# Layer-norm statistics of the later token groups moved from per-group slices of large buffers into one fixed small set, with the ordering for its reuse

A Trainium2 kernel in raw Bass, reviewed for correctness before it was run.

## The reference

~~~python
import numpy as np
import jax
import jax.numpy as jnp
def _softmax(x, axis=-1):
    return jax.nn.softmax(x, axis=axis)
def _gelu(x):
    return jax.nn.gelu(x, approximate=True)
def _silu(x):
    return jax.nn.silu(x)
def _sigmoid(x):
    return jax.nn.sigmoid(x)
def _layernorm(x, axis=-1, eps=1e-05):
    m = jnp.mean(x, axis=axis, keepdims=True)
    v = jnp.var(x, axis=axis, keepdims=True)
    return (x - m) / jnp.sqrt(v + eps)
def _scatter_add(tgt, idx, src, axis=0):
    return tgt.at[idx].add(src)
def _segment_sum(src, seg, n):
    return jax.ops.segment_sum(src, seg, n)
kernel_name = 'mk_prb_d1_jaxref_r4_0e6463'
def setup_inputs(seed: int=0):
    np.random.seed(seed)
    _w = jnp.asarray
    def _L0_attn_setup():
        import jax, jax.numpy as jnp
        import numpy as np
        EMBED_DIM = 256
        NUM_HEADS = 16
        HEAD_DIM = EMBED_DIM // NUM_HEADS
        ROPE_BASE = 10000.0
        def _rope(t):
            hd = t.shape[-1]
            half = hd // 2
            S = t.shape[2]
            inv_freq = 1.0 / ROPE_BASE ** (jnp.arange(half, dtype=jnp.float32) / half)
            ang = jnp.arange(S, dtype=jnp.float32)[:, None] * inv_freq[None, :]
            cos, sin = (jnp.cos(ang), jnp.sin(ang))
            t1, t2 = (t[..., :half], t[..., half:])
            return jnp.concatenate([t1 * cos - t2 * sin, t1 * sin + t2 * cos], axis=-1)
        def _attention_mc(x, Wq, Wk, Wv, Wo):
            B, S, D = x.shape
            H, hd = (NUM_HEADS, HEAD_DIM)
            q = (x @ Wq.T).reshape(B, S, H, hd).transpose(0, 2, 1, 3)
            k = (x @ Wk.T).reshape(B, S, H, hd).transpose(0, 2, 1, 3)
            v = (x @ Wv.T).reshape(B, S, H, hd).transpose(0, 2, 1, 3)
            q = _rope(q)
            k = _rope(k)
            scale = 1.0 / jnp.sqrt(jnp.float32(hd))
            scores = jnp.einsum('bhqd,bhkd->bhqk', q, k) * scale
            causal = jnp.tril(jnp.ones((S, S), dtype=bool))
            scores = jnp.where(causal, scores, jnp.finfo(scores.dtype).min)
            attn = jax.nn.softmax(scores, axis=-1)
            out = jnp.einsum('bhqk,bhkd->bhqd', attn, v)
            out = out.transpose(0, 2, 1, 3).reshape(B, S, D)
            return out @ Wo.T
        key = jax.random.key(seed)
        ks = jax.random.split(key, 5)
        B, S, D = (2, 512, EMBED_DIM)
        bound = 1.0 / np.sqrt(D)
        x = jax.random.normal(ks[0], (B, S, D), dtype=jnp.float32)
        Wq = jax.random.uniform(ks[1], (D, D), dtype=jnp.float32, minval=-bound, maxval=bound)
        Wk = jax.random.uniform(ks[2], (D, D), dtype=jnp.float32, minval=-bound, maxval=bound)
        Wv = jax.random.uniform(ks[3], (D, D), dtype=jnp.float32, minval=-bound, maxval=bound)
        Wo = jax.random.uniform(ks[4], (D, D), dtype=jnp.float32, minval=-bound, maxval=bound)
        return {'x': x, 'Wq': Wq, 'Wk': Wk, 'Wv': Wv, 'Wo': Wo}
    _L0_attn_in = _L0_attn_setup()
    def _L0_ffn_setup():
        import jax, jax.numpy as jnp
        import numpy as np
        BLOCK = 16
        _GRID = jnp.array([0.0, 0.5, 1.0, 1.5, 2.0, 3.0, 4.0, 6.0], dtype=jnp.float32)
        _MID = jnp.array([0.25, 0.75, 1.25, 1.75, 2.5, 3.5, 5.0], dtype=jnp.float32)
        def fp4_quant_dequant(x):
            shape = x.shape
            xb = x.reshape(shape[:-1] + (shape[-1] // BLOCK, BLOCK))
            scale = jnp.max(jnp.abs(xb), axis=-1, keepdims=True) / 6.0
            scale = jnp.maximum(scale, jnp.float32(1e-12))
            xn = xb / scale
            idx = jnp.searchsorted(_MID, jnp.abs(xn))
            q = _GRID[idx] * jnp.sign(xn) * scale
            return q.reshape(shape)
        def fp4_linear(x, w):
            xq = fp4_quant_dequant(x)
            wq = fp4_quant_dequant(w)
            return jnp.einsum('bsk,nk->bsn', xq, wq)
        key = jax.random.key(seed)
        k1, k2, k3, k4 = jax.random.split(key, 4)
        H, I = (256, 704)
        x = jax.random.normal(k1, (4, 1024, H), dtype=jnp.float32)
        w_gate = jax.random.normal(k2, (I, H), dtype=jnp.float32) * 0.02
        w_up = jax.random.normal(k3, (I, H), dtype=jnp.float32) * 0.02
        w_down = jax.random.normal(k4, (H, I), dtype=jnp.float32) * 0.02
        return {'x': x, 'w_gate': w_gate, 'w_up': w_up, 'w_down': w_down}
    _L0_ffn_in = _L0_ffn_setup()
    _d = {'L0_attn_x': _L0_attn_in['x'], 'L0_attn_Wq': _L0_attn_in['Wq'], 'L0_attn_Wk': _L0_attn_in['Wk'], 'L0_attn_Wv': _L0_attn_in['Wv'], 'L0_attn_Wo': _L0_attn_in['Wo'], 'L0_ffn_w_gate': _L0_ffn_in['w_gate'], 'L0_ffn_w_up': _L0_ffn_in['w_up'], 'L0_ffn_w_down': _L0_ffn_in['w_down']}
    _x0 = _d['L0_attn_x']
    _d['L0_attn_x'] = jax.random.normal(jax.random.fold_in(jax.random.key(seed), 1), (4, 2048, 256), dtype=_x0.dtype)
    del _x0
    return _d
def reference(L0_attn_x, L0_attn_Wq, L0_attn_Wk, L0_attn_Wv, L0_attn_Wo, L0_ffn_w_gate, L0_ffn_w_up, L0_ffn_w_down):
    def _L0_attn_ref(x, Wq, Wk, Wv, Wo):
        import jax, jax.numpy as jnp
        import numpy as np
        EMBED_DIM = 256
        NUM_HEADS = 16
        HEAD_DIM = EMBED_DIM // NUM_HEADS
        ROPE_BASE = 10000.0
        def _rope(t):
            hd = t.shape[-1]
            half = hd // 2
            S = t.shape[2]
            inv_freq = 1.0 / ROPE_BASE ** (jnp.arange(half, dtype=jnp.float32) / half)
            ang = jnp.arange(S, dtype=jnp.float32)[:, None] * inv_freq[None, :]
            cos, sin = (jnp.cos(ang), jnp.sin(ang))
            t1, t2 = (t[..., :half], t[..., half:])
            return jnp.concatenate([t1 * cos - t2 * sin, t1 * sin + t2 * cos], axis=-1)
        def _attention_mc(x, Wq, Wk, Wv, Wo):
            B, S, D = x.shape
            H, hd = (NUM_HEADS, HEAD_DIM)
            q = (x @ Wq.T).reshape(B, S, H, hd).transpose(0, 2, 1, 3)
            k = (x @ Wk.T).reshape(B, S, H, hd).transpose(0, 2, 1, 3)
            v = (x @ Wv.T).reshape(B, S, H, hd).transpose(0, 2, 1, 3)
            q = _rope(q)
            k = _rope(k)
            scale = 1.0 / jnp.sqrt(jnp.float32(hd))
            scores = jnp.einsum('bhqd,bhkd->bhqk', q, k) * scale
            causal = jnp.tril(jnp.ones((S, S), dtype=bool))
            scores = jnp.where(causal, scores, jnp.finfo(scores.dtype).min)
            attn = jax.nn.softmax(scores, axis=-1)
            out = jnp.einsum('bhqk,bhkd->bhqd', attn, v)
            out = out.transpose(0, 2, 1, 3).reshape(B, S, D)
            return out @ Wo.T
        return _attention_mc(x, Wq, Wk, Wv, Wo)
    def _L0_ffn_ref(x, w_gate, w_up, w_down):
        import jax, jax.numpy as jnp
        import numpy as np
        BLOCK = 16
        _GRID = jnp.array([0.0, 0.5, 1.0, 1.5, 2.0, 3.0, 4.0, 6.0], dtype=jnp.float32)
        _MID = jnp.array([0.25, 0.75, 1.25, 1.75, 2.5, 3.5, 5.0], dtype=jnp.float32)
        def fp4_quant_dequant(x):
            shape = x.shape
            xb = x.reshape(shape[:-1] + (shape[-1] // BLOCK, BLOCK))
            scale = jnp.max(jnp.abs(xb), axis=-1, keepdims=True) / 6.0
            scale = jnp.maximum(scale, jnp.float32(1e-12))
            xn = xb / scale
            idx = jnp.searchsorted(_MID, jnp.abs(xn))
            q = _GRID[idx] * jnp.sign(xn) * scale
            return q.reshape(shape)
        def fp4_linear(x, w):
            xq = fp4_quant_dequant(x)
            wq = fp4_quant_dequant(w)
            return jnp.einsum('bsk,nk->bsn', xq, wq)
        gate = fp4_linear(x, w_gate)
        y = fp4_linear(x, w_up)
        h = jax.nn.silu(gate) * y
        return fp4_linear(h, w_down)
    x = L0_attn_x
    xn = _layernorm(x, axis=-1)
    x = x + _L0_attn_ref(xn, L0_attn_Wq, L0_attn_Wk, L0_attn_Wv, L0_attn_Wo) + _L0_ffn_ref(xn, L0_ffn_w_gate, L0_ffn_w_up, L0_ffn_w_down)
    return x
_drawn_inputs = setup_inputs
def setup_inputs(seed=0):
    import zlib
    import numpy as np
    out = dict(_drawn_inputs(seed))
    spreads = {}
    factors = {'L0_attn_Wq': 7.254, 'L0_attn_Wk': 6.983}
    for name, (base, spread) in spreads.items():
        noise = np.random.default_rng([zlib.crc32(name.encode()), seed]).standard_normal(out[name].shape)
        drawn = base * np.exp(spread * noise) if base else spread * noise
        out[name] = jnp.asarray(drawn.astype(out[name].dtype))
    for name, factor in factors.items():
        out[name] = (out[name] * factor).astype(out[name].dtype)
    return out
~~~

## The kernel before

This version passed the check below.

Parts that the change does not touch are left out, as marked.

~~~python
from contextlib import ExitStack
import numpy as np
import concourse.bass as bass
from concourse import mybir
from concourse.bass import ds
ALU = mybir.AluOpType
ACT = mybir.ActivationFunctionType
F32 = mybir.dt.float32
I32 = mybir.dt.int32
BF16 = mybir.dt.bfloat16
AX = mybir.AxisListType
P = 128
BATCH, SEQ, DIM, HEADS, INNER = 4, 2048, 256, 16, 704
HEAD = DIM // HEADS
KT = DIM // P
GROUP = 512
GT = GROUP // P
TILES = BATCH * SEQ // P
GROUPS = BATCH * SEQ // GROUP
HG = 4
HGS = HEADS // HG
GU = 2 * INNER
IT = -(-INNER // P)
FP4_BLOCK = 16
FP4_DOWN = 1.0 - 2.0 ** -21
LN_EPS = 1e-5
MASK = -3.0e38
PARTS = 3
TERMS = PARTS * (PARTS + 1) // 2
ROWS = TERMS * HEAD
ROWS_M = ROWS + PARTS
VW = 2 * HEAD
QB = SEQ // GROUP
KB = SEQ // P
ITERS = HGS * BATCH
LEAD = 0.52
ONE_PAIR = float(np.array([0x3F803F80], np.uint32).view(np.float32)[0])
WEIGH_AT, WEIGH_STEPS = 3, 2
ORDER = ("stssttsststtssttsstsssstsststsststsssrtststststststostssstststssttststststsststssttsstststssstss"
# ... lines 40 to 51 left out
def loop(nc, eng, count):
    return nc.Fori(0, count, engines=[eng.engine], hint_back_edge=True)
def await_on(sp, passed, sem, value):
    sp.wait_ge(sem, value)
    sp.sem_inc(passed, 1)
MAGIC = 2.0 ** 22
def fp4_scaled(nc, link, src, amax, nscale, inv, scaled, between=None):
# ... lines 59 to 65 left out
    return nc.vector.scalar_tensor_tensor(out=scaled.rearrange("p (n b) -> p n b", b=FP4_BLOCK), in0=blocks,
                                          scalar=-FP4_DOWN, in1=inv.unsqueeze(2).broadcast_to(shape),
                                          op0=ALU.mult, op1=ALU.mult)
def fp4_rounded(nc, link, scaled, magic, nscale, out, between=None):
    shape = [out.shape[0], out.shape[1] // FP4_BLOCK, FP4_BLOCK]
    link(nc.vector.scalar_tensor_tensor(out=scaled, in0=magic, scalar=1.25 * MAGIC, in1=scaled,
                                        op0=ALU.max, op1=ALU.add))
    link(nc.vector.scalar_tensor_tensor(out=scaled, in0=magic, scalar=1.25 * MAGIC, in1=scaled,
                                        op0=ALU.max, op1=ALU.subtract))
    if between is not None:
        between()
    return nc.vector.tensor_tensor(out.rearrange("p (n b) -> p n b", b=FP4_BLOCK),
                                   scaled.rearrange("p (n b) -> p n b", b=FP4_BLOCK),
                                   nscale.unsqueeze(2).broadcast_to(shape), ALU.mult)
FP4_LINKS = 5
def norm_ffn_qkv(nc, d, x_all, woT, identf):
    with ExitStack() as ctx:
        def sb(name, shape, dtype=F32):
            return ctx.enter_context(nc.sbuf_tensor(name, shape, dtype))
        def sem(name):
            return ctx.enter_context(nc.semaphore(name))
        gu = ctx.enter_context(nc.psum_tensor("gu", [P, 2, 3 * 512], F32))
        misc = ctx.enter_context(nc.psum_tensor("misc", [P, 2, 512], F32))
        wqkvT = sb("wqkvT_sb", [P, KT, 3 * DIM])
        wguT = sb("wguT", [P, KT, GU])
        wdT = sb("wdT", [P, IT, DIM])
        stats = sb("stats", [P, TILES, 6])
        mean = sb("mean", [P, TILES])
        std = sb("std", [P, TILES])
        var = sb("var", [P, TILES])
        rstd = sb("rstd", [P, TILES])
        nmr = sb("nmr", [P, TILES])
        xn = sb("xn", [P, GT, DIM])
        xq = sb("xq", [P, GT, DIM])
        xT = sb("xT", [P, 2 * KT, GROUP])
        silu = sb("silu", [P, 2, INNER])
        hid = sb("hid", [P, INNER])
        hq = sb("hq", [P, 2, IT * P])
        hT = sb("hT", [P, 2, IT, P])
        amax = sb("amax", [P, 6 * DIM // FP4_BLOCK])
        scale = sb("scale", [P, 6 * DIM // FP4_BLOCK])
        inv = sb("inv", [P, 6 * DIM // FP4_BLOCK])
        nscale = sb("nscale", [P, 2, INNER // FP4_BLOCK])
        scaled = sb("scaled", [P, 2, INNER])
        magic = sb("magic", [P, 2, INNER])
        raw = sb("raw", [P, 4, GROUP])
        turned = sb("turned", [P, 4, GROUP])
        cs = sb("cs", [P, 2, GROUP])
        parts = sb("parts", [P, PARTS, 4, GROUP], BF16)
        vt = sb("vt", [P, HGS, GT, HG, VW])
        wd_raw = sb("wd_raw", [P, KT, INNER])
# ... lines 117 to 163 left out
        GU_ROWS = slice(0, 5), slice(5, GU // P)
        HALF, HALVES = GT // 2, 2
        QUANTISED = GT + HALVES
        ahead = [("x", 0), ("x", 1)] + [("qk", f) for f in range(4)]
        lead = [(*job, 0) for job in ahead] + [("v", 0, 0), ("xq", 0, 0), ("xq", 1, 0)] + [("wd", i, 0) for i in (0, 2, 4, 5)]
        BEFORE_XQ = lead.index(("xq", 0, 0))
# ... lines 170 to 179 left out
        LEAD = len(lead)
        job_no = {None: numbered(lead), True: numbered(jobs(True)), False: numbered(jobs(False))}
        BANK_JOBS = len(job_no[True]) // 2
# ... lines 183 to 206 left out
        def _(sp):
            xr = d["x"].rearrange("(t p) k -> p t k", p=P)
            wr = d["w_gu"].rearrange("(r p) k -> p r k", p=P)
            sp.dma_start(x_all[:, 0:GT, :], xr[:, 0:GT, :]).then_inc(x_first, 16)
            for n, rows in enumerate(GU_ROWS):
                sp.dma_start(wgu_raw[:, rows, :], wr[:, rows, :]).then_inc(gu_loaded[n], 16)
            sp.dma_start(wd_raw[:], d["w_down"].rearrange("(r p) k -> p r k", p=P)).then_inc(w_loaded, 16)
            def angles(g):
                sp.dma_start(cs[:, 0, :], d["cos"][:, ds(g * GROUP, GROUP)]).then_inc(cs_loaded, 16)
                sp.dma_start(cs[:, 1, :], d["sin"][:, ds(g * GROUP, GROUP)]).then_inc(cs_loaded, 16)
            def store_part(g, p):
                for f in range(4):
# ... lines 219 to 223 left out
            def group(g, more):
                if more:
                    await_on(sp, sp_passed, turned_ready, g + 2)
                    angles(g + 1)
                await_on(sp, sp_passed, part1_ready, g + 1)
                store_part(g, 0)
                for t in range(1, GT):
                    wait_taken(sp, g, more, ("v", t, 0))
                    sp.sem_inc(sp_passed, 1)
                sp.dma_start(d["vscr"][:, ds(g, 1)].rearrange("h g p c -> p (h g) c"),
                             vt[:].rearrange("p h t a b -> p h (t a b)")).then_inc(v_stored, 16)
                await_on(sp, sp_passed, part2_ready, g + 1)
                store_part(g, 1)
                await_on(sp, sp_passed, part3_ready, g + 2)
                store_part(g, 2)
            angles(0)
            for g in range(1, GROUPS):
                sp.dma_start(x_all[:, g * GT:(g + 1) * GT, :], xr[:, g * GT:(g + 1) * GT, :]).then_inc(x_loaded, 16)
            sp.dma_start(woT[:], d["woT"].rearrange("(t p) n -> p t n", p=P)).then_inc(wo_loaded, 16)
            with sp.Fori(0, GROUPS - 1) as g:
                group(g, True)
            group(GROUPS - 1, False)
            await_on(sp, sp_passed, parts_stored, GROUPS * PARTS * 4 * 16 + 1)
            await_on(sp, sp_passed, v_stored, GROUPS * 16 + 1)
            await_on(sp, sp_passed, wo_loaded, 16)
        @block.tensor
        def _(pe):
# ... lines 251 to 254 left out
            def job(g, more, kind, t, ahead):
# ... lines 256 to 269 left out
                if kind == "x":
                    pe.wait_ge(xn_ready, group * GT + HALF * (t + 1))
                elif kind == "xq":
                    pe.wait_ge(xq_ready, group * 2 + t + 1)
# ... lines 274 to 309 left out
            pe.wait_ge(qkv_loaded, 2 * 16)
            for kind, t, ahead in lead[:BEFORE_XQ]:
                job(None, None, kind, t, ahead)
            pe.wait_ge(w_quantised, 2)
            for k in range(KT):
                turn_gate(k)
            for kind, t, ahead in lead[BEFORE_XQ:]:
                job(None, None, kind, t, ahead)
            pe.wait_ge(w_taken, KT)
            pe.wait_ge(pads_set, 2)
            wait_taken(pe, None, None, ("xq", 0, 0))
            with pe.Fori(0, GROUPS - 1) as g:
                for kind, t, ahead in jobs(True):
                    job(g, True, kind, t, ahead)
            for kind, t, ahead in jobs(False):
                job(GROUPS - 1, False, kind, t, ahead)
        @block.scalar
        def _(act):
            def norm(g, t):
                nc.scalar.activation(xn[:, t, :], x_all[:, ds(g * GT + t, 1), :].rearrange("p a b -> p (a b)"),
                                     ACT.Identity, scale=rstd[:, ds(g * GT + t, 1)],
                                     bias=nmr[:, ds(g * GT + t, 1)]).then_inc(xn_ready, 1)
            def deviation(tiles, done):
                act.wait_ge(var_ready, done)
                nc.scalar.activation(std[:, tiles], var[:, tiles], ACT.Sqrt).then_inc(std_ready, 1)
            act.dma_start(identf[:], d["identf"]).then_inc(qkv_loaded, 16)
            act.dma_start(wqkvT[:], d["wqkvT"].rearrange("(t p) n -> p t n", p=P)).then_inc(qkv_loaded, 16)
            deviation(slice(0, GT), 1)
            act.wait_ge(ln_ready, 1)
            for t in range(GT):
                norm(0, t)
            def weight_magnitude(n):
                piece, room, magic_room, _ = weights[n]
                w = piece.shape[1]
                act.wait_ge(w_scaled, n + 1)
                nc.scalar.activation(magic_room[:, 0:w], room[:, 0:w], ACT.Abs, scale=MAGIC).then_inc(w_magic, 1)
            def take_gate(k):
                act.wait_ge(w_turned, k + 1)
                nc.scalar.copy(wguT[:, k, :], gu[:, k, 0:GU]).then_inc(w_taken, 1)
            def take(g, more, kind, t, ahead):
                group = ahead if g is None else g + ahead
                bank = misc[:, bank_use(g, more, (kind, t, ahead))[0], :]
                wait_full(act, g, more, (kind, t, ahead))
                if kind in ("x", "xq"):
                    k0 = 0 if kind == "x" else KT
                    dst = xT[:, k0:k0 + KT, t * HALF * P:(t + 1) * HALF * P]
                    src = bank.rearrange("p (k c) -> p k c", c=HALF * P)
                elif kind == "qk":
                    if t == 0:
# ... lines 359 to 376 left out
            def magnitude(n, par, w):
                act.wait_ge(scaled_ready, n + 1)
                nc.scalar.activation(magic[:, par, 0:w], scaled[:, par, 0:w], ACT.Abs, scale=MAGIC).then_inc(magic_ready, 1)
            def group(g, more):
                def taken(kind, *tiles, ahead=0):
                    for t in tiles:
                        if more or not ahead:
                            take(g, more, kind, t, ahead)
                def norms(*tiles):
                    for u in tiles:
                        if more:
                            norm(g + 1, u)
                def gate(t):
                    act.wait_ge(gu_full, g * GT + t + 1)
                    nc.scalar.activation(silu[:, t % 2, :], gu[:, t % 2, 0:INNER], ACT.Silu).then_inc(silu_ready, 1)
                def magnitude_h(t):
                    magnitude(g * QUANTISED + HALVES + t, t % 2, INNER)
                def magnitude_x(half):
                    if more:
                        magnitude(g * QUANTISED + HALVES + GT + half, half, HALF * DIM)
                if more:
                    act.wait_ge(next_var, g + 1)
                    nc.scalar.activation(std[:, ds((g + 1) * GT, GT)], var[:, ds((g + 1) * GT, GT)], ACT.Sqrt
                                         ).then_inc(next_std, 1)
                gate(0)
                if more:
                    act.wait_ge(next_ln, g + 1)
                norms(0, 1, 2)
                taken("v", 1)
                magnitude_h(0)
                gate(1)
                gate(2)
                taken("h0", 0)
                taken("h1", 0)
                magnitude_h(1)
                act.wait_ge(rope_ready, g + 2)
                act.wait_ge(parts_stored, g * (PARTS * 4 * 16) + 1)
                nc.scalar.copy(parts[:, 0, :, :], raw[:]).then_inc(part1_ready, 1)
                gate(3)
                magnitude_h(2)
                taken("v", 2)
                norms(3)
# ... lines 419 to 449 left out
            take_gate(0)
            magnitude(1, 1, HALF * DIM)
            take_gate(1)
            lead_taken(("xq", 0), ("xq", 1))
            weight_magnitude(2)
            lead_taken(("wd", 0), ("wd", 2), ("wd", 4), ("wd", 5))
            with act.Fori(0, GROUPS - 1) as g:
                group(g, True)
            group(GROUPS - 1, False)
        @block.gpsimd
        def _(pool):
            nc.gpsimd.memset(vt[:], 1.0).then_inc(vt_set, 1)
            for s, n in ((bank_free[0], 1), (bank_free[1], 1), (gu_free, 2), (turned_ready, 1), (rope_ready, 1),
                         (rest_ready, 1), (part3_ready, 1), (parts_stored, 1), (v_stored, 1)):
                pool.sem_inc(s, n)
            POOL_LINKS = 11
            def variance_and_scale(j):
                done = [j * POOL_LINKS]
                at = ds((j + 1) * GT, GT)
                even, odd = stats[:, at, 0:3], stats[:, at, 3:6]
                m, sd, v, r, n = (a[:, at] for a in (mean, std, var, rstd, nmr))
                def linked(ins):
                    done[0] = done[0] + 1
                    ins.then_inc(pool_link, 1)
                    await_on(pool, pool_passed, pool_link, done[0])
                await_on(pool, pool_passed, next_stats, j + 1)
                linked(nc.gpsimd.tensor_tensor(m, even[:, :, 1], odd[:, :, 1], ALU.add))
                linked(nc.gpsimd.tensor_tensor(n, even[:, :, 1], odd[:, :, 1], ALU.subtract))
                linked(nc.gpsimd.tensor_tensor(v, even[:, :, 2], odd[:, :, 2], ALU.add))
                linked(nc.gpsimd.tensor_tensor(n, n, n, ALU.mult))
                linked(nc.gpsimd.tensor_scalar(n, n, 0.25, LN_EPS, ALU.mult, ALU.add))
                linked(nc.gpsimd.tensor_scalar(v, v, 1.0 / DIM, None, ALU.mult))
                linked(nc.gpsimd.tensor_scalar(m, m, -0.5, None, ALU.mult))
                nc.gpsimd.tensor_tensor(v, v, n, ALU.add).then_inc(next_var, 1)
                await_on(pool, pool_passed, next_recip, j + 1)
                linked(nc.gpsimd.tensor_tensor(n, r, r, ALU.mult))
                linked(nc.gpsimd.tensor_tensor(n, n, v, ALU.mult))
                linked(nc.gpsimd.tensor_scalar(n, n, -0.5, 1.5, ALU.mult, ALU.add))
                linked(nc.gpsimd.tensor_tensor(r, r, n, ALU.mult))
                nc.gpsimd.tensor_tensor(n, m, r, ALU.mult).then_inc(next_ln, 1)
            with pool.Fori(0, GROUPS - 1) as j:
                variance_and_scale(j)
        @block.vector
        def _(dve):
            link = Chain(dve, dve_chain)
            nc.vector.memset(hq[:, :, INNER:IT * P], 0.0).then_inc(pads_set, 1)
            def scale_w(n):
                piece, room, _, scales = weights[n]
                w = piece.shape[1]
                b = w // FP4_BLOCK
                fp4_scaled(nc, link, piece, amax[:, 0:b], scales[:, 0:b], inv[:, 0:b], room[:, 0:w]).then_inc(w_scaled, 1)
            def round_w(n):
                piece, room, magic_room, scales = weights[n]
                w = piece.shape[1]
                dve.wait_ge(w_magic, n + 1)
                fp4_rounded(nc, link, room[:, 0:w], magic_room[:, 0:w], scales[:, 0:w // FP4_BLOCK], piece
                            ).then_inc(w_quantised, 1)
                dve.wait_ge(w_quantised, n + 1)
            def statistics(tiles):
                for t in tiles:
                    last = nc.vector.bn_stats(stats[:, t, :], x_all[:, t, :])
                link(last)
            def next_statistics(g):
                for t in range(GT):
                    at = ds(g * GT + t, 1)
                    last = nc.vector.bn_stats(stats[:, at, :].rearrange("p a b -> p (a b)"),
                                              x_all[:, at, :].rearrange("p a b -> p (a b)"))
                last.then_inc(next_stats, 1)
            def variances(tiles):
                at = slice(tiles.start, tiles.stop)
                even, odd = stats[:, at, 0:3], stats[:, at, 3:6]
                m, sd, v, r, n = (a[:, at] for a in (mean, std, var, rstd, nmr))
                nc.vector.tensor_tensor(m, even[:, :, 1], odd[:, :, 1], ALU.add)
                nc.vector.tensor_tensor(sd, even[:, :, 1], odd[:, :, 1], ALU.subtract)
                link(nc.vector.tensor_tensor(v, even[:, :, 2], odd[:, :, 2], ALU.add))
                nc.vector.tensor_scalar(m, m, 0.5, None, ALU.mult)
                nc.vector.tensor_scalar(v, v, 1.0 / DIM, LN_EPS, ALU.mult, ALU.add)
                link(nc.vector.scalar_tensor_tensor(out=sd, in0=sd, scalar=0.25, in1=sd, op0=ALU.mult, op1=ALU.mult))
                nc.vector.tensor_tensor(v, v, sd, ALU.add).then_inc(var_ready, 1)
            def reciprocals(tiles, done):
                m, sd, v, r, n = (a[:, tiles.start:tiles.stop] for a in (mean, std, var, rstd, nmr))
                dve.wait_ge(std_ready, done)
                link(nc.vector.reciprocal(r, sd))
                link(nc.vector.tensor_tensor(n, r, r, ALU.mult))
                link(nc.vector.tensor_tensor(n, n, v, ALU.mult))
                link(nc.vector.tensor_scalar(n, n, -0.5, 1.5, ALU.mult, ALU.add))
                link(nc.vector.tensor_tensor(r, r, n, ALU.mult))
                nc.vector.scalar_tensor_tensor(out=n, in0=m, scalar=-1.0, in1=r, op0=ALU.mult,
                                               op1=ALU.mult).then_inc(ln_ready, 1)
            def scaled_to(n, par, src, between=None):
                w = src.shape[1]
# ... lines 541 to 550 left out
            def scale_x(g, n, half, between=None):
                dve.wait_ge(xn_ready, g * GT + HALF * (half + 1))
                scaled_to(n, half, halves_of(xn, half), between)
            def round_x(n, half, before=None):
# ... lines 555 to 557 left out
            LOW, HIGH = slice(0, 4, 2), slice(1, 4, 2)
            def spread(c, n):
                return cs[:, c, :].unsqueeze(1).broadcast_to([P, n, GROUP])
            def rope_products(g, more):
# ... lines 562 to 566 left out
                link(nc.vector.tensor_tensor(turned[:, HIGH, :], raw[:, LOW, :], spread(1, 2), ALU.mult))
                nc.vector.tensor_tensor(raw[:], raw[:], spread(0, 4), ALU.mult).then_inc(turned_ready, 1)
            def rope_sums(g):
                dve.wait_ge(turned_ready, g + 2)
                nc.vector.tensor_tensor(raw[:, LOW, :], raw[:, LOW, :], turned[:, LOW, :], ALU.subtract)
                nc.vector.tensor_tensor(raw[:, HIGH, :], raw[:, HIGH, :], turned[:, HIGH, :],
                                        ALU.add).then_inc(rope_ready, 1)
            def second_rest(g):
                dve.wait_ge(part1_ready, g + 1)
                nc.vector.tensor_tensor(turned[:], raw[:], parts[:, 0, :, :], ALU.subtract).then_inc(rest_ready, 1)
            def third_part(g):
                dve.wait_ge(part2_ready, g + 1)
                nc.vector.tensor_tensor(parts[:, 2, :, :], turned[:], parts[:, 1, :, :],
                                        ALU.subtract).then_inc(part3_ready, 1)
            def scale_h(g, t):
                n = g * QUANTISED + HALVES + t
                dve.wait_ge(silu_ready, g * GT + t + 1)
                dve.wait_ge(scaled_ready, n)
                nc.vector.tensor_tensor(hid[:], silu[:, t % 2, :], gu[:, t % 2, INNER:GU], ALU.mult).then_inc(gu_free, 1)
                dve.wait_ge(gu_free, g * GT + t + 3)
                scaled_to(n, t % 2, hid[:])
# ... lines 588 to 591 left out
            def add_down(g, more, t):
                b, _ = bank_use(g, more, ("down", t, 0))
                wait_full(dve, g, more, ("down", t, 0))
                xt = x_all[:, ds(g * GT + t, 1), :].rearrange("p a b -> p (a b)")
                nc.vector.tensor_tensor(xt, misc[:, b, 0:DIM], xt, ALU.add).then_inc(bank_free[b], 1)
            dve.wait_ge(x_first, 16)
            statistics(range(0, GT))
# ... lines 599 to 607 left out
            scale_x(0, 0, 0)
            scale_x(0, 1, 1)
            round_x(0, 0)
            round_x(1, 1)
            dve.wait_ge(w_loaded, 16)
            dve.wait_ge(xq_ready, 2)
            scale_w(2)
            dve.wait_ge(x_loaded, (GROUPS - 1) * 16)
            next_statistics(1)
            round_w(2)
            rope_products(0, None)
            first = link.n
            per_group = FP4_LINKS * (GT + 2) + 1
            def group(g, more, further):
                link.enter(g * per_group + first)
                ahead = g * QUANTISED + HALVES + GT
                rope_sums(g)
                if further:
                    next_statistics(g + 2)
                if more:
                    at = ds((g + 1) * GT, GT)
                    dve.wait_ge(next_std, g + 1)
                    nc.vector.reciprocal(rstd[:, at], std[:, at]).then_inc(next_recip, 1)
                scale_h(g, 0)
                round_h(g, more, 0)
                scale_h(g, 1)
                scale_h(g, 2)
                round_h(g, more, 1)
                round_h(g, more, 2, lambda: add_down(g, more, 0))
                scale_h(g, 3)
                second_rest(g)
                add_down(g, more, 1)
                if more:
                    scale_x(g + 1, ahead, 0)
                round_h(g, more, 3)
                if more:
                    round_x(ahead, 0, g)
                    scale_x(g + 1, ahead + 1, 1, lambda: add_down(g, more, 2))
                else:
                    add_down(g, more, 2)
                third_part(g)
# ... lines 649 to 717 left out
SUM_ROWS, SPLIT, LAST = QB * HEADS, (BATCH - 2) * QB, (BATCH - 1) * QB
# ... lines 719 to 731 left out
def load_recips(eng, d, recips, b, loaded):
    for p in range(PARTS):
        eng.dma_start(recips[p * HEADS:(p + 1) * HEADS], d["rscr"][p, b].rearrange("q h c -> h q c")
                      ).then_inc(loaded, 16)
def split_recips(pool, nc, links, base, rest, parts):
    nc.gpsimd.tensor_copy(parts[0], rest).then_inc(links, 1)
    pool.wait_ge(links, base + 1)
    nc.gpsimd.tensor_tensor(rest, rest, parts[0], ALU.subtract).then_inc(links, 1)
    pool.wait_ge(links, base + 2)
    nc.gpsimd.tensor_copy(parts[1], rest).then_inc(links, 1)
    pool.wait_ge(links, base + 3)
    return nc.gpsimd.tensor_tensor(parts[2], rest, parts[1], ALU.subtract)
def attention(nc, d, identf, qs0, ks0, ahead, sums, pickb, recips):
    plan, STEPS = attention_plan()
    HEAD_STEPS = HG * STEPS
    SCORE_SLOTS, TILE_SLOTS, PROB_STEPS = 3, 4, 2 * WEIGH_STEPS
    PROB_SLOTS = PROB_STEPS * HG
    ROW_COLS, ROW_LANDS = HG * PARTS * GT, HG * 16
    ahead_places = {e: n for n, e in enumerate(e for e in plan if e[0] in ("tile", "row") and e[-1])}
    places = {more: ring_places(plan, more) for more in (True, False)}
    AHEAD_USES, USES = len(ahead_places), len(places[True])
# ... lines 753 to 762 left out
    with ExitStack() as ctx:
        def sb(name, shape, dtype=F32):
            return ctx.enter_context(nc.sbuf_tensor(name, shape, dtype))
        def sem(name):
            return ctx.enter_context(nc.semaphore(name))
        score = ctx.enter_context(nc.psum_tensor("score", [P, SCORE_SLOTS, GROUP], F32))
        acc = ctx.enter_context(nc.psum_tensor("acc", [P, GROUP], F32))
        tile = ctx.enter_context(nc.psum_tensor("tile", [P, TILE_SLOTS, GROUP], F32))
# ... lines 771 to 816 left out
        def _(sp):
# ... lines 818 to 836 left out
            def store(it, e):
                qb = e[1]
                await_on(sp, sp_passed, acc_taken, it * QB + qb + 2)
                dst = d["oscr"].rearrange("h g p c -> (h g) p c")[ds(it * QB + qb, 1)]
                sp.dma_start(dst.rearrange("a p c -> (a p) c"), acc_sb[:, qb % 2, :]).then_inc(out_stored[qb % 2], 16)
            def place_row(it, par, more, e):
                n, _ = place(it, more, e)
                await_on(sp, sp_passed, tile_taken, n + 1 + TILE_SLOTS)
                qb = e[1]
                for h in range(HG):
# ... lines 847 to 854 left out
            def keep_recips():
                await_on(sp, sp_passed, pick_ready, 1)
                await_on(sp, sp_passed, recips_split, 1)
                for p in range(PARTS):
                    sp.dma_start(batch_recips(d, p, slice(0, BATCH - 1)), sum_parts[:, p, :, :]).then_inc(recips_stored, 16)
                await_on(sp, sp_passed, recips_stored, PARTS * 16)
                for b in range(BATCH - 2):
                    load_recips(sp, d, recips[:, b * QB:(b + 1) * QB, :], b, recips_loaded)
            def iteration(it, par, more):
                last = QB - 1
                for e in plan:
                    if e[0] == "row" and (more or not e[-1]):
                        place_row(it, (par + e[-1]) % 2, more, e)
                        if more is False and e[1] == last - 1:
                            for stored in out_stored:
                                await_on(sp, sp_passed, stored, it * (QB // 2 * 16) + 1)
                            await_on(sp, sp_passed, scores_ready, it * HEAD_STEPS)
                            for b in range(BATCH - 1):
                                load_sums(sp, d, sums[:, b, :], b, sums_loaded)
# ... lines 874 to 881 left out
                    elif e[0] == "scores" and e[1] % HG == HG - 1 and more is True:
                        n, qb, kb = e[2:5]
                        if n == last_step[qb]:
                            await_on(sp, sp_passed, scores_ready, it * HEAD_STEPS + HG * (n + 1))
                            stack(qs[par], 0, it + 2, qb, q_loaded[par][qb])
                        if qb == last and kb % GT == GT - 1:
                            await_on(sp, sp_passed, scores_ready, it * HEAD_STEPS + HG * (n + 1))
                            stack(ks[par], 1, it + 2, kb // GT, k_loaded[par][kb // GT])
                if more is True:
                    await_on(sp, sp_passed, pv_done, it * STEPS + STEPS + PROB_STEPS)
                    v_load(par, it + 2)
            with loop(nc, sp, ITERS // 2 - 1) as i:
# ... lines 894 to 896 left out
            iteration(ITERS - 1, 1, False)
            await_on(sp, sp_passed, ahead_loaded, len(ahead) * HGS * 16)
            await_on(sp, sp_passed, recips_loaded, (BATCH - 2) * PARTS * 16)
            await_on(sp, sp_passed, out_stored[0], ITERS * QB // 2 * 16 + 1)
            await_on(sp, sp_passed, out_stored[1], ITERS * QB // 2 * 16 + 1)
        @block.tensor
        def _(pe):
# ... lines 904 to 907 left out
            def max_tile(it, more, i, par, e):
# ... lines 909 to 918 left out
                mm.then_inc(tile_full, 1)
            def max_row(it, more, at, e):
                if it is None:
                    pe.wait_ge(identb_ready, 2)
                pe.wait_ge(top_ready, at * QB + e[1] + 1)
                bank = tile_slot(it, more, e)
                nc.tensor.matmul(bank[:, 0:P], top_parts[:, e[1], :], identb[:],
# ... lines 926 to 978 left out
        def _(act):
# ... lines 980 to 986 left out
            def exponentials(it, e):
# ... lines 988 to 992 left out
                nc.scalar.activation(prob[:, k % PROB_SLOTS, 0:width], score[:, k % SCORE_SLOTS, 0:width],
                                     ACT.Exp, scale=HEAD ** -0.5).then_inc(probs_ready, 1)
            def take_acc(it, e):
                act.wait_ge(pv_done, it * STEPS + e[1] + 1 + PROB_STEPS)
# ... lines 997 to 1008 left out
        def _(pool):
# ... lines 1010 to 1012 left out
            for par in range(2):
                nc.gpsimd.memset(ks[par][ROWS:P, :, :].rearrange("p h c -> p (h c)").bitcast(F32), ONE_PAIR
                                 ).then_inc(ones_ready, 1)
            pool.wait_ge(ones_ready, 2)
            TOP_LINKS = 3
            def split_maxima(number, qb):
                part = top_parts[:, qb, 0:ROW_COLS].rearrange("q (h p j) -> q j h p", p=PARTS, j=GT)
                m, r = (a[:].rearrange("p (j h) -> p j h", h=HG) for a in (topm, rest))
                done = number * TOP_LINKS
                await_on(pool, pool_passed, topm_ready, number + 1)
                nc.gpsimd.tensor_copy(part[:, :, :, 0], m).then_inc(pool_links, 1)
                await_on(pool, pool_passed, pool_links, done + 1)
                nc.gpsimd.tensor_tensor(r, m, part[:, :, :, 0], ALU.subtract).then_inc(pool_links, 1)
                await_on(pool, pool_passed, pool_links, done + 2)
                nc.gpsimd.tensor_copy(part[:, :, :, 1], r).then_inc(pool_links, 1)
                await_on(pool, pool_passed, pool_links, done + 3)
                nc.gpsimd.tensor_tensor(part[:, :, :, 2], r, part[:, :, :, 1], ALU.subtract).then_inc(top_ready, 1)
            def iteration(it, more):
                for e in plan:
# ... lines 1032 to 1038 left out
            iteration(ITERS - 1, False)
            pool.wait_ge(recips_ready, 1)
            split_recips(pool, nc, pool_links, ITERS * QB * TOP_LINKS, sums, [sum_parts[:, p] for p in range(PARTS)]
                         ).then_inc(recips_split, 1)
        @block.vector
        def _(dve):
# ... lines 1045 to 1050 left out
            def reduce_tile(it, more, e):
# ... lines 1052 to 1057 left out
                for h in range(heads):
                    head = bank[:, h * width:(h + 1) * width]
                    last = nc.vector.tensor_tensor_reduce(
                        out=head, in0=head, in1=mask[:, GROUP - width:GROUP],
                        scale=1.0, scalar=MASK, op0=ALU.add, op1=ALU.max, accum_out=top[:, j, h0 + h, c:c + 1])
                last.then_inc(tile_taken, 1)
            def maxima(it, more, number, qb):
                n, _ = place(it, more, last_tile[qb])
# ... lines 1066 to 1093 left out
            dve.wait_ge(sums_loaded, (BATCH - 1) * QB * 16)
            nc.vector.reciprocal(sums, sums).then_inc(recips_ready, 1)
def out_projection(nc, d, x_all, woT, ahead, pickb, recips, out):
    FIRST = len(ahead)
    Y_SLOTS = 4
    with ExitStack() as ctx:
        def sb(name, shape, dtype=F32):
            return ctx.enter_context(nc.sbuf_tensor(name, shape, dtype))
        def sem(name):
            return ctx.enter_context(nc.semaphore(name))
        spread = ctx.enter_context(nc.psum_tensor("o_spread", [P, 2, KT, GROUP], F32))
        prod = ctx.enter_context(nc.psum_tensor("o_prod", [P, GT, 512], F32))
# ... lines 1106 to 1173 left out
        @block.gpsimd
        def _(pool):
            pool.wait_ge(recips_ready, GT)
            split_recips(pool, nc, split_links, 0, sums[:], [sum_parts[:, p, :] for p in range(PARTS)]
                         ).then_inc(recips_split, 1)
        @block.vector
        def _(dve):
            def scale(g):
                if g >= FIRST:
                    dve.wait_ge(att_loaded[g - FIRST], HGS * 16)
                if g >= 2:
                    dve.wait_ge(prod_full, (g - 1) * GT)
                for k in range(KT):
                    dve.wait_ge(spread_full, g * KT + k + 1)
                    nc.vector.tensor_tensor(scaledT[g % 2][:, k, :], attT[g][:, k, :], spread[:, g % 2, k, :],
                                            ALU.mult).then_inc(scaled_ready, 1)
            scale(0)
            scale(1)
            for g in range(GROUPS):
                if g >= Y_SLOTS:
                    dve.wait_ge(y_stored[g % Y_SLOTS], g // Y_SLOTS * 16)
                for t in range(GT):
                    dve.wait_ge(prod_full, g * GT + t + 1)
                    nc.vector.tensor_tensor(y[g % Y_SLOTS][:, t, :], prod[:, t, 0:DIM], x_all[:, g * GT + t, :],
                                            ALU.add).then_inc(prod_taken, 1)
                if g + 2 < GROUPS:
                    scale(g + 2)
                if g < GT:
                    if not g:
                        dve.wait_ge(sums_loaded, QB * 16)
                    piece = sums[:, g * P:(g + 1) * P]
                    nc.vector.reciprocal(piece, piece).then_inc(recips_ready, 1)
def program(nc, d, out):
    d["qkp"] = nc.dram_tensor("qkp", [2, HGS, GROUPS, PARTS * HEAD, HG, GROUP], BF16).ap()
    d["vscr"] = nc.dram_tensor("vscr", [HGS, GROUPS, P, GT * HG * VW], F32).ap()
    d["oscr"] = nc.dram_tensor("oscr", [HGS, GROUPS, P, GROUP], F32).ap()
    d["rscr"] = nc.dram_tensor("rscr", [PARTS, BATCH, QB, HEADS, GROUP], BF16).ap()
    with nc.sbuf_tensor("x_all", [P, TILES, DIM], F32) as x_all, nc.sbuf_tensor("woT_sb", [P, KT, DIM], F32) as woT, \
            nc.sbuf_tensor("identf_sb", [P, P], F32) as identf:
        norm_ffn_qkv(nc, d, x_all, woT, identf)
        with nc.sbuf_tensor("qs0", [P, HG, SEQ], BF16) as qs0, nc.sbuf_tensor("ks0", [P, HG, SEQ], BF16) as ks0, \
                nc.sbuf_tensor("pickb", [PARTS * HEADS, DIM], BF16) as pickb, \
                nc.sbuf_tensor("recips", [PARTS * HEADS, SPLIT, GROUP], BF16) as recips:
# ... lines 1217 to 1222 left out
def constants():
# ... lines 1224 to 1234 left out
    return {"spread": spread, "cos": np.tile(cos, (1, BATCH)), "sin": np.tile(sin, (1, BATCH)).astype(np.float32), "mask": mask,
# ... lines 1236 to 1239 left out
def kernel(L0_attn_x, L0_attn_Wq, L0_attn_Wk, L0_attn_Wv, L0_attn_Wo, L0_ffn_w_gate, L0_ffn_w_up, L0_ffn_w_down):
# ... lines 1241 to 1252 left out
    d = {k: nc.dram_tensor(f"in_{k}", v.shape, mybir.dt.from_np(v.dtype), kind="ExternalInput").ap()
         for k, v in a.items()}
    out = nc.dram_tensor("out", (BATCH * SEQ, DIM), F32, kind="ExternalOutput").ap()
# ... lines 1256 to 1259 left out
~~~

## The change

In the first phase, the layer-norm statistics of every group after the first used to live in slices of `stats`, `mean`, `var`, `std`, `rstd` and `nmr`, addressed by the loop counter on three engines. The new version gives those groups one fixed set of group-sized buffers (`stats1`, `mean1`, `var1`, `std1`, `rstd1`, `nmr1`), so the loops use static addresses. A separate `square1` takes the temporary role that the bias buffer had. A Vector wait on `next_var` and a GpSimd wait on `next_ln` order the reuse from trip to trip, while group 0 keeps its old buffers.

~~~diff
--- before.py
+++ after.py
@@ -94,8 +94,11 @@
         std = sb("std", [P, TILES])
         var = sb("var", [P, TILES])
         rstd = sb("rstd", [P, TILES])
         nmr = sb("nmr", [P, TILES])
+        stats1 = sb("stats1", [P, GT, 6])
+        mean1, var1, std1, square1, rstd1, nmr1 = (sb(name, [P, GT]) for name in
+                                                   ("mean1", "var1", "std1", "square1", "rstd1", "nmr1"))
         xn = sb("xn", [P, GT, DIM])
         xq = sb("xq", [P, GT, DIM])
         xT = sb("xT", [P, 2 * KT, GROUP])
         silu = sb("silu", [P, 2, INNER])
@@ -324,21 +327,20 @@
             for kind, t, ahead in jobs(False):
                 job(GROUPS - 1, False, kind, t, ahead)
         @block.scalar
         def _(act):
-            def norm(g, t):
+            def norm(g, t, scales=rstd1, biases=nmr1):
                 nc.scalar.activation(xn[:, t, :], x_all[:, ds(g * GT + t, 1), :].rearrange("p a b -> p (a b)"),
-                                     ACT.Identity, scale=rstd[:, ds(g * GT + t, 1)],
-                                     bias=nmr[:, ds(g * GT + t, 1)]).then_inc(xn_ready, 1)
+                                     ACT.Identity, scale=scales[:, t:t + 1], bias=biases[:, t:t + 1]).then_inc(xn_ready, 1)
             def deviation(tiles, done):
                 act.wait_ge(var_ready, done)
                 nc.scalar.activation(std[:, tiles], var[:, tiles], ACT.Sqrt).then_inc(std_ready, 1)
             act.dma_start(identf[:], d["identf"]).then_inc(qkv_loaded, 16)
             act.dma_start(wqkvT[:], d["wqkvT"].rearrange("(t p) n -> p t n", p=P)).then_inc(qkv_loaded, 16)
             deviation(slice(0, GT), 1)
             act.wait_ge(ln_ready, 1)
             for t in range(GT):
-                norm(0, t)
+                norm(0, t, rstd, nmr)
             def weight_magnitude(n):
                 piece, room, magic_room, _ = weights[n]
                 w = piece.shape[1]
                 act.wait_ge(w_scaled, n + 1)
@@ -395,10 +397,9 @@
                     if more:
                         magnitude(g * QUANTISED + HALVES + GT + half, half, HALF * DIM)
                 if more:
                     act.wait_ge(next_var, g + 1)
-                    nc.scalar.activation(std[:, ds((g + 1) * GT, GT)], var[:, ds((g + 1) * GT, GT)], ACT.Sqrt
-                                         ).then_inc(next_std, 1)
+                    nc.scalar.activation(std1[:], var1[:], ACT.Sqrt).then_inc(next_std, 1)
                 gate(0)
                 if more:
                     act.wait_ge(next_ln, g + 1)
                 norms(0, 1, 2)
@@ -464,30 +465,30 @@
                 pool.sem_inc(s, n)
             POOL_LINKS = 11
             def variance_and_scale(j):
                 done = [j * POOL_LINKS]
-                at = ds((j + 1) * GT, GT)
-                even, odd = stats[:, at, 0:3], stats[:, at, 3:6]
-                m, sd, v, r, n = (a[:, at] for a in (mean, std, var, rstd, nmr))
+                even, odd = stats1[:, :, 0:3], stats1[:, :, 3:6]
+                m, v, q, r, n = (a[:] for a in (mean1, var1, square1, rstd1, nmr1))
                 def linked(ins):
                     done[0] = done[0] + 1
                     ins.then_inc(pool_link, 1)
                     await_on(pool, pool_passed, pool_link, done[0])
                 await_on(pool, pool_passed, next_stats, j + 1)
                 linked(nc.gpsimd.tensor_tensor(m, even[:, :, 1], odd[:, :, 1], ALU.add))
-                linked(nc.gpsimd.tensor_tensor(n, even[:, :, 1], odd[:, :, 1], ALU.subtract))
+                linked(nc.gpsimd.tensor_tensor(q, even[:, :, 1], odd[:, :, 1], ALU.subtract))
                 linked(nc.gpsimd.tensor_tensor(v, even[:, :, 2], odd[:, :, 2], ALU.add))
-                linked(nc.gpsimd.tensor_tensor(n, n, n, ALU.mult))
-                linked(nc.gpsimd.tensor_scalar(n, n, 0.25, LN_EPS, ALU.mult, ALU.add))
+                linked(nc.gpsimd.tensor_tensor(q, q, q, ALU.mult))
+                linked(nc.gpsimd.tensor_scalar(q, q, 0.25, LN_EPS, ALU.mult, ALU.add))
                 linked(nc.gpsimd.tensor_scalar(v, v, 1.0 / DIM, None, ALU.mult))
                 linked(nc.gpsimd.tensor_scalar(m, m, -0.5, None, ALU.mult))
-                nc.gpsimd.tensor_tensor(v, v, n, ALU.add).then_inc(next_var, 1)
+                nc.gpsimd.tensor_tensor(v, v, q, ALU.add).then_inc(next_var, 1)
                 await_on(pool, pool_passed, next_recip, j + 1)
-                linked(nc.gpsimd.tensor_tensor(n, r, r, ALU.mult))
-                linked(nc.gpsimd.tensor_tensor(n, n, v, ALU.mult))
-                linked(nc.gpsimd.tensor_scalar(n, n, -0.5, 1.5, ALU.mult, ALU.add))
-                linked(nc.gpsimd.tensor_tensor(r, r, n, ALU.mult))
+                linked(nc.gpsimd.tensor_tensor(q, r, r, ALU.mult))
+                linked(nc.gpsimd.tensor_tensor(q, q, v, ALU.mult))
+                linked(nc.gpsimd.tensor_scalar(q, q, -0.5, 1.5, ALU.mult, ALU.add))
+                linked(nc.gpsimd.tensor_tensor(r, r, q, ALU.mult))
                 nc.gpsimd.tensor_tensor(n, m, r, ALU.mult).then_inc(next_ln, 1)
+                await_on(pool, pool_passed, next_ln, j + 1)
             with pool.Fori(0, GROUPS - 1) as j:
                 variance_and_scale(j)
         @block.vector
         def _(dve):
@@ -510,11 +511,10 @@
                     last = nc.vector.bn_stats(stats[:, t, :], x_all[:, t, :])
                 link(last)
             def next_statistics(g):
                 for t in range(GT):
-                    at = ds(g * GT + t, 1)
-                    last = nc.vector.bn_stats(stats[:, at, :].rearrange("p a b -> p (a b)"),
-                                              x_all[:, at, :].rearrange("p a b -> p (a b)"))
+                    last = nc.vector.bn_stats(stats1[:, t, :],
+                                              x_all[:, ds(g * GT + t, 1), :].rearrange("p a b -> p (a b)"))
                 last.then_inc(next_stats, 1)
             def variances(tiles):
                 at = slice(tiles.start, tiles.stop)
                 even, odd = stats[:, at, 0:3], stats[:, at, 3:6]
@@ -622,13 +622,13 @@
                 link.enter(g * per_group + first)
                 ahead = g * QUANTISED + HALVES + GT
                 rope_sums(g)
                 if further:
+                    dve.wait_ge(next_var, g + 1)
                     next_statistics(g + 2)
                 if more:
-                    at = ds((g + 1) * GT, GT)
                     dve.wait_ge(next_std, g + 1)
-                    nc.vector.reciprocal(rstd[:, at], std[:, at]).then_inc(next_recip, 1)
+                    nc.vector.reciprocal(rstd1[:], std1[:]).then_inc(next_recip, 1)
                 scale_h(g, 0)
                 round_h(g, more, 0)
                 scale_h(g, 1)
                 scale_h(g, 2)
~~~

## The check

The check is the build for the chip, then a run in the instruction-level simulator with its race detector on. The run must end, and the outputs must be finite and agree with the reference within bounds. The ways it can end:

A. it passes
B. a data race: two accesses to the same memory (SBUF, PSUM or DRAM) that nothing orders, a PSUM bank conflict among them
C. a semaphore race: a wait that different increments can meet, or an increment or clear that is not ordered with a wait and can change what the wait sees
D. deadlock or hang: instructions wait on each other for ever, whether the build finds the cycle, the simulator stops, or the run times out
E. NaN or inf turns up in an output or on the way
F. wrong values: finite, but they differ from the reference by more than the check allows
G. a read of memory that was never written or still holds another tile's data, or an access out of bounds
H. the build refuses the kernel: no space, an operand or instruction that the hardware rules do not allow, or a check of the builder such as low-precision accumulation
I. the chip stops the program with an error

## The review, before the run

Slices that were private to a group are now shared by all 15 later groups. The risk is therefore a write of trip g+1 that lands before a read of trip g. Each buffer is traced below, with GpSimd trip j=g preparing group g+1.

**stats1.** The Vector engine writes it in `next_statistics(g + 2)` during trip g. GpSimd trip g reads group g+1's values in its first three operations. The new `dve.wait_ge(next_var, g + 1)` is met only by GpSimd trip g's `v + q`, which comes after those three linked reads. In the other direction GpSimd waits for `next_stats` at j+1. The prologue's `next_statistics(1)` gives 1 and trip g gives g+2, so trip j sees exactly its own data. The other three `bn_stats` precede the incrementing one on the same in-order engine.

**var1.** GpSimd writes it, and ScalarE reads it for the Sqrt. GpSimd's next write is in trip g+1. By then trip g has passed `next_recip`, which follows `next_std`, which is the completion of that Sqrt. GpSimd's own read in `q * v` is linked.

**std1.** ScalarE rewrites it after `next_var` reaches g+2. GpSimd posts that only after `next_recip` reached g+1, so the previous reciprocal has finished reading.

**rstd1.** This is the most delicate buffer: the Vector engine writes it, GpSimd refines it, and ScalarE reads it in four norms, the last of them (`norms(3)`) well into the trip. The Vector engine's next reciprocal waits for `next_std` at g+2. That increment comes from ScalarE's Sqrt at the head of trip g+1, behind all four norms in program order. The kernel already relies on a later in-order instruction covering earlier reads: `reduce_tile` increments `tile_taken` only on its last reduction. GpSimd's read in `n = m * r` is covered too, because trip g+1 posts `next_var` only after the new `next_ln` wait.

**nmr1.** ScalarE's norm 3 may still be pending when GpSimd starts trip g+1. With the old use of `n` as a temporary, the early subtraction would have overwritten a live bias. Now `q` takes that write, and `n` is written only after `next_recip` at g+2, which lies behind the Sqrt that follows the norms.

**mean1 and square1.** These are private to GpSimd. The Trainium skill's GPSIMD Engine Reference says consecutive Pool instructions are no barrier between its cores. The last `m * r` is now followed by `await_on(pool, pool_passed, next_ln, j + 1)`, which protects `mean1` from the next trip's first write. Every `q` hazard is linked or lies behind `next_recip`.

**Counts.** Linked calls are 7 before `next_var` and 4 after `next_recip`, 11 in all, which equals `POOL_LINKS`. The final waited operation uses `next_ln`, so the link base is unchanged. GpSimd runs 15 trips. `next_var` cannot reach g+2 before the Vector engine passes g+1, because trip g+1 needs the `next_stats` that follows this wait. ScalarE's wait on `next_var` is likewise tied through `next_recip`.

**Deadlock.** The new Vector wait needs GpSimd trip g up to `next_var`. That needs `next_stats` at g+1 and `next_recip` at g, both posted in trip g-1 or the prologue. The following `next_std` wait already implied the same event. GpSimd's wait on `next_ln` is on its own finished work.

**Shapes and initialisation.** `stats1[:, t, :]` is `[P, 6]` and all four tiles are written. `even[:, :, 1]` and `mean1[:]` are both `[P, 4]`, and `scales[:, t:t+1]` is `[P, 1]`. Group 0 calls `norm(0, t, rstd, nmr)` with columns 0 to 3, as before.

**Numerics.** The formulas and their order are unchanged; only the temporary has another name.

**Space.** The new tensors take 96 + 6 × 16 = 192 bytes per partition before padding. The visible tensors plus an estimated 11 KiB for the raw gate and up weights come to about 202,000 bytes, against the roughly 212,992 usable bytes in the SBUF page. The left-out allocations are the remaining doubt.

The place that deserves the least trust is the reuse of `rstd1` and `nmr1` against ScalarE's late norm. It closes through the Sqrt's `next_std`.

A 91%, B 4%, C 1%, D 1%, E 0.5%, F 0.5%, G 0.5%, H 1.3%, I 0.2%

Forecast: A

## The result

The version passed the check. It also gave the right result on a Trainium2 chip.

## An earlier try

An earlier version of this change failed with a data race:

~~~text
RaceCondition: Single-core race (core 0)
WRITE(mean1) without proper synchronization with prior op READ(mean1) which is Pool instruction #19, but this WRITE is only synchronized with Pool instructions through #18.
Prior Instruction I-979 :  PL TensorTensor out=[dt.float32@nmr1_set:[[4, 128], [1, 4]]] in=[dt.float32@mean1_set:[[4, 128], [1, 4]], dt.float32@rstd1_set:[[4, 128], [1, 4]]] op=AluOpType.mult  update:S[next_ln]++1
Current Instruction I-919 :  PL TensorTensor out=[dt.float32@mean1_set:[[4, 128], [1, 4]]] in=[dt.float32@stats1_set+1:[[24, 128], [6, 4]], dt.float32@stats1_set+4:[[24, 128], [6, 4]]] op=AluOpType.add  update:S[pool_link]++1
~~~

From that version to this one:

~~~diff
--- before.py
+++ after.py
@@ -481,18 +481,19 @@
                 linked(nc.gpsimd.tensor_scalar(v, v, 1.0 / DIM, None, ALU.mult))
                 linked(nc.gpsimd.tensor_scalar(m, m, -0.5, None, ALU.mult))
                 nc.gpsimd.tensor_tensor(v, v, q, ALU.add).then_inc(next_var, 1)
                 await_on(pool, pool_passed, next_recip, j + 1)
                 linked(nc.gpsimd.tensor_tensor(q, r, r, ALU.mult))
                 linked(nc.gpsimd.tensor_tensor(q, q, v, ALU.mult))
                 linked(nc.gpsimd.tensor_scalar(q, q, -0.5, 1.5, ALU.mult, ALU.add))
                 linked(nc.gpsimd.tensor_tensor(r, r, q, ALU.mult))
                 nc.gpsimd.tensor_tensor(n, m, r, ALU.mult).then_inc(next_ln, 1)
+                await_on(pool, pool_passed, next_ln, j + 1)
             with pool.Fori(0, GROUPS - 1) as j:
                 variance_and_scale(j)
         @block.vector
         def _(dve):
             link = Chain(dve, dve_chain)
             nc.vector.memset(hq[:, :, INNER:IT * P], 0.0).then_inc(pads_set, 1)
             def scale_w(n):
                 piece, room, _, scales = weights[n]
                 w = piece.shape[1]
~~~

## Which parts matter

Each of these was run through the same check:

- the change without its part at lines 477 to 490 (from `linked(nc.gpsimd.tensor_tensor(n, even[:, :, 1], odd[:, :, 1], ALU.sub`) of the kernel before: failed with a data race ("RaceCondition: Single-core race (core 0) / WRITE(mean1) without proper synchronization with prior op READ(mean1) which is Pool instruction #19, but this WRITE is only synchronized with Pool instructions through #18. / Prior Instruction I-979 :  PL TensorTensor out=[dt.float32@nmr1_set:[[4, 128], [1, 4]]] in=[dt.float32@mean1_set:[[4, 128], [1, 4]], dt.float32@rstd1_set:[[4, 128], [1, 4]]] op=AluOpType.mult  update:S[next_ln]++1")
- the change without its part at lines 514 to 630 (from `at = ds(g * GT + t, 1)`) of the kernel before: read memory that it had not written, or went out of bounds ("RuntimeError: Attempt to read data for sbuf tensor stats1 (id: 18) accessed memory that's uninitialized")

## Why

Group g+1's statistics used to sit in their own slices of `stats`, `mean`, `var`, `rstd` and `nmr`. Groups 1 to 15 now share one set, so each trip's writes must come after the previous trip's last reads.

**mean1.** The earlier try decides this one. It differed only in lacking `await_on(pool, pool_passed, next_ln, j + 1)`, and it failed with a race between the read in I-979, `nc.gpsimd.tensor_tensor(n, m, r, ALU.mult)`, and the write in I-919, the add that opens the loop body.
- The add stands before the multiply in the body, so it can only follow the multiply by coming round the loop.
- The multiply was the only reader of `m` that GpSimd did not wait on. The `linked` call before it had been waited on, which fits "only synchronized with Pool instructions through #18".
- `next_stats` did not supply the order. Vector posts it after a wait on `next_var`, and `next_var` fires before that multiply.

With the wait added, the check passes. The run without lines 477 to 490 gives the same message.

**nmr1.** The old body used `n` as scratch near its start. With a shared `nmr1`, that write could meet ScalarE's late `norms(3)` of the trip before. The new body uses `square1` and writes `n` only after `next_recip` reaches g+2. That lies behind `next_std`, and so behind the Sqrt at the head of ScalarE's next trip and the four norms before it. The run without lines 477 to 490 also restored `n` as scratch, but it stopped on `mean1` first. Keeping the `next_ln` wait and restoring only the scratch use was not run.

**rstd1.** Vector's `nc.vector.reciprocal(rstd1[:], std1[:])` follows `dve.wait_ge(next_std, g + 1)`. In the next trip that wait is met by a Sqrt that stands behind the norms in ScalarE's order. The `next_ln` wait also covers GpSimd's read of `r`, because `next_var` of the next trip comes after it. The order does not rest on that Sqrt alone: `scale_x(g + 1, ahead + 1, 1, ...)` in Vector's trip g waits until `xn_ready` counts all four norms of group g+1, and this stands before the reciprocal of trip g+1.

**stats1.** `dve.wait_ge(next_var, g + 1)` stands before `next_statistics(g + 2)`. GpSimd posts that value with `v + q`, after the three linked operations that read `even` and `odd`. Nothing else shown orders those reads before Vector's overwrite. Dropping only this wait was not run. The run without lines 514 to 630 also sent `bn_stats` back to `stats`, so it stopped on the uninitialized `stats1`. It shows that writer and reader must move together, and nothing about the wait.

**var1 and std1.** GpSimd rewrites `var1` only in a trip that follows its own `next_recip`, which follows the Sqrt that read it. ScalarE rewrites `std1` after a `next_var` that lies behind the reciprocal's `next_recip`.

**Counts and deadlock.** There are 7 linked calls before `next_var` and 4 after `next_recip`, 11 in all, equal to `POOL_LINKS`. The new GpSimd wait uses `next_ln`, so the link base does not shift. In Vector's trip the new wait stands before the `next_std` wait. What it waits for needs `next_stats` at g+1, posted in the prologue or in trip g-1, and `next_recip` at g, posted by Vector's trip g-1 (for g = 0, none is needed). No cycle forms, and the run ended.

The arithmetic is unchanged apart from the scratch name. The pass shows that the set of waits is enough for this check; of the single waits, the runs show only the `next_ln` wait to be needed for it.

## On a chip

This version gave the right result on a Trainium2 chip, so nothing is left open for its values on that run. No chip run of the earlier try is shown: the Trainium skill's GPSIMD Engine Reference warns of stale reads when a Pool instruction reads partitions that a different core wrote, whereas here the multiply and the add use the same partitions, so whether the missing wait would ever corrupt a value on silicon rests on nothing shown.

## The review in hindsight

The forecast was right. The deciding step was "The last `m * r` is now followed by `await_on(pool, pool_passed, next_ln, j + 1)`, which protects `mean1` from the next trip's first write." The earlier try failed on exactly that pair. The review also saw that the same wait covers GpSimd's read of `rstd1`, and that `square1` keeps early scratch writes out of `nmr1`.

One support was weaker than it looked. The review rested the `mean1` hazard on the rule that Pool instructions are no barrier between cores, but that rule concerns partitions written by a different core, and both instructions here cover the same partitions. What the code does show is that the multiply was the only GpSimd operation reading `m` that was neither `linked` nor followed by a wait on its own completion before `m` was written again. The simulator's detector treats that as a race.

## What to carry to other kernels

When slices private to each trip become one shared buffer, list every reader of the old value, the last instruction of the body included, and find the wait that puts it before the next trip's first write. Do this for reads and writes on the same engine too: the detector refused a GpSimd write that followed an unwaited GpSimd read. A semaphore posted before the last reader orders nothing for that reader, and a run that stops at one fault says nothing about other waits removed with it.
